# A change to a kernel

A Trainium2 kernel in raw Bass. Each change is traced through the code before it is run; then its result is given, and at the end why.

## The inputs

From the reference program:

~~~python
kernel_name = 'mk_dlrm_tower_d1_rec_r8_937e51'
~~~

The reference program's inputs, by name, type and shape:

~~~text
r_dense_features: float32 [512, 128]
ids: int32 [512, 26]
tbl_0: float32 [1250, 128]
tbl_1: float32 [1000, 128]
tbl_2: float32 [1250, 128]
tbl_3: float32 [125000, 128]
tbl_4: float32 [12500, 128]
tbl_5: float32 [1250, 128]
tbl_6: float32 [1000, 128]
tbl_7: float32 [1000, 128]
tbl_8: float32 [12500, 128]
tbl_9: float32 [12500, 128]
tbl_10: float32 [1000, 128]
tbl_11: float32 [1250, 128]
tbl_12: float32 [12500, 128]
tbl_13: float32 [1000, 128]
tbl_14: float32 [12500, 128]
tbl_15: float32 [1000, 128]
tbl_16: float32 [1000, 128]
tbl_17: float32 [1250, 128]
tbl_18: float32 [12500, 128]
tbl_19: float32 [12500, 128]
tbl_20: float32 [1250, 128]
tbl_21: float32 [1000, 128]
tbl_22: float32 [1000, 128]
tbl_23: float32 [12500, 128]
tbl_24: float32 [1000, 128]
tbl_25: float32 [1000, 128]
W_top1: float32 [607, 512]
b_top1: float32 [512]
W_top2: float32 [512, 256]
b_top2: float32 [256]
W_top3: float32 [256, 1]
~~~

## The kernel

This version passes the check below. Lines that stand in the diff are not repeated here, as marked.

~~~python
from contextlib import ExitStack
from itertools import combinations
import numpy as np
import concourse.bass as bass
from concourse import mybir
ALU = mybir.AluOpType
ACT = mybir.ActivationFunctionType
F32 = mybir.dt.float32
F32R = mybir.dt.float32r
I32 = mybir.dt.int32
U32 = mybir.dt.uint32
P = 128
BATCH, DIM, TABLES = 512, 128, 26
TILES = BATCH // P
FEATURES = TABLES + 1
H1, H2 = 512, 256
ROWS = [1250, 1000, 1250, 125000, 12500, 1250, 1000, 1000, 12500, 12500, 1000, 1250, 12500,
        1000, 12500, 1000, 1000, 1250, 12500, 12500, 1250, 1000, 1000, 12500, 1000, 1000]
ONEHOT = [1, 6, 7, 10, 13, 15, 16, 21, 22, 24]
GATHERED = [t for t in range(TABLES) if t not in ONEHOT]
NOH, NG = len(ONEHOT), len(GATHERED)
CHUNKS = 8
PADDED_ROWS = P * CHUNKS
PARTS = 2
SLOT_FEATURE = [0] + [1 + t for t in ONEHOT] + [1 + t for t in GATHERED]
AGAIN = [0] + [1 + NOH + g for g in range(4)]
SLOTS = FEATURES + len(AGAIN)
VECTORS = 12
SINGLES = FEATURES - 2 * VECTORS
SINGLES_AT = 3
QUADS = P // 4
UNITS = [(0, 8, 0), (8, 8, 1), (16, 8, 0), (24, 8, 1)]
REGION_BANKS = [2, 2]
BLOCKS = 3
CLASSES = VECTORS // BLOCKS
SCALAR_MOVES = (2, 3)
# ... lines 37 to 50 stand in the diff
    return sum(cast_pieces(k) for k in range(i)) + piece
def vector_of(slot):
    return SINGLES_AT + slot if slot < SINGLES else (slot - SINGLES) // 2
def plan_pairs():
    rows_of = [[f] + [FEATURES + n for n, g in enumerate(AGAIN) if g == f] for f in range(FEATURES)]
    pair_at = {}
    def place(pair, seen):
        for a, b in (pair, pair[::-1]):
            for r in rows_of[a]:
                cell = (r, vector_of(b))
                if cell in seen:
                    continue
                seen.add(cell)
                if cell not in pair_at or place(pair_at[cell][0], seen):
                    pair_at[cell] = (pair, b)
                    return True
        return False
    for pair in combinations(range(FEATURES), 2):
        assert place(pair, set())
    return pair_at
# ... lines 71 to 117 stand in the diff
            return ctx.enter_context(nc.sbuf_tensor(name, shape, dt))
        def sem(name):
            return ctx.enter_context(nc.semaphore(name))
        idx = sb("idx", [P, TILES * TABLES], I32)
        ids_in = sb("ids_in", [NOH, BATCH], I32)
        ids_r = sb("ids_r", [NOH, BATCH], F32R)
        pick = sb("pick", [NOH, NOH], F32R)
# ... lines 125 to 136 stand in the diff
        pairs = sb("pairs", [P, 2, BLOCKS, P])
        wp = sb("wp", [P, BLOCKS, H1])
        wd = sb("wd", [P, 3, H1])
        denseT = sb("denseT", [P, BATCH])
        b1_sb = sb("b1_sb", [P, H1 // P])
        w2_sb = sb("w2_sb", [P, H1 // P, H2])
        b2_bc = sb("b2_bc", [P, H2])
        w3_bc = sb("w3_bc", [P, H2])
        h1T = sb("h1T", [P, 2, H1 // P, P])
        h2 = sb("h2", [P, H2])
# ... lines 147 to 153 stand in the diff
        ids_loaded = sem("ids_loaded")
# ... lines 155 to 162 stand in the diff
        w2_loaded = sem("w2_loaded")
        b2_loaded = sem("b2_loaded")
        w3_loaded = sem("w3_loaded")
        rows_in = [[sem(f"rows_in{p}_{g}") for g in range(len(GROUPS))] for p in range(TILES)]
        last_row_in = [[sem(f"last_row_in{p}_{g}") for g in range(len(GROUPS))] for p in range(TILES)]
        ident_zeroed = sem("ident_zeroed")
        ident_ready = sem("ident_ready")
        row_ready = sem("row_ready")
        minus_row_ready = sem("minus_row_ready")
        odd_overlaid = sem("odd_overlaid")
        wd_summed = sem("wd_summed")
        distance_ready = sem("distance_ready")
        onehots_ready = {"scalar": sem("onehots_by_scalar"), "vector": sem("onehots_by_vector")}
        high_ready = sem("high_ready")
        parts_ready = sem("parts_ready")
        bank_full = sem("bank_full")
        freed = {"scalar": sem("freed_by_scalar"), "vector": sem("freed_by_vector")}
        gram_full = sem("gram_full")
        base_copied = sem("base_copied")
# ... lines 182 to 193 stand in the diff
            def load_table(i):
                if i >= 3:
# ... lines 196 to 209 stand in the diff
            sp.dma_start(w2_sb[:], w2).then_inc(w2_loaded, 16)
            sp.dma_start(b2_bc[:], b2.broadcast_to([P, H2])).then_inc(b2_loaded, 16)
            sp.dma_start(w3_bc[:], w3.broadcast_to([P, H2])).then_inc(w3_loaded, 16)
            sp.wait_ge(y_turned, 1)
            sp.dma_start(out.rearrange("(t p) o -> t (p o)", t=TILES), y_rows[:]).then_inc(y_stored, 16)
            sp.wait_ge(y_stored, 16)
        @block.gpsimd
        def _(pool):
            nc.gpsimd.memset(ident[:], 0.0).then_inc(ident_zeroed, 1)
            pool.wait_ge(ident_zeroed, 1)
            nc.gpsimd.affine_select(out=ident[:], in_=ident[:], compare_op=ALU.not_equal, fill=1.0, base=0,
                                    pattern=[[-1, P]], channel_multiplier=1).then_inc(ident_ready, 1)
            nc.gpsimd.iota(row[:], [[1, CHUNKS]], base=0, channel_multiplier=CHUNKS,
                           allow_small_or_imprecise_dtypes=True).then_inc(row_ready, 1)
            nc.gpsimd.iota(minus_row[:], [[-1, CHUNKS]], base=0, channel_multiplier=-CHUNKS,
# ... lines 225 to 237 stand in the diff
                    if t >= SHORT_RUNS_FROM or g % 2:
                        pool.wait_ge(rows_in[t][g], 16 * (len(group) - 1))
        def unit_columns(s, slots, vectors):
            _, t, u = s
            first_quad, quads, region = UNITS[u]
            return (stage[:, t % 2, :, vectors, first_quad:first_quad + quads],
                    gram[region][:, 0:quads, 0:4 * FEATURES].rearrange("p q (j c) -> p j c q", j=4)[:, :, slots, :])
        def overlay_mask(columns, quads):
            n = columns.stop - columns.start
            return overlaid[:, columns].unsqueeze(1).unsqueeze(3).broadcast_to([P, 4, n, quads])
# ... lines 248 to 253 stand in the diff
            return chunks[:n - SCALAR_CHUNKS], chunks[n - SCALAR_CHUNKS:]
# ... lines 255 to 292 stand in the diff
                    act.wait_ge(table_loaded[i], 16)
                    if i >= 2:
                        act.wait_ge(bank_full, USE[("onehot", i - 2)] + 1)
                    c = cast_columns(i, piece)
                    nc.scalar.copy(parts[:, i % 2, 0, c], table[:, i % 3, c]).then_inc(high_ready, 1)
# ... lines 298 to 309 stand in the diff
                                             scale=-1.0).then_inc(onehots_ready["scalar"], 1)
                elif s[0] == "gram":
                    n = len(UNITS) * s[1] + s[2]
                    act.wait_ge(gram_full, n + 1)
                    t, u = s[1:]
                    if t >= 2 and u == 0:
# ... lines 316 to 329 stand in the diff
                        act.wait_ge(bank_full, USE[("layer2", s[1] - 2)] + 1)
                    for dst, src, bias in hidden(s):
# ... lines 332 to 353 stand in the diff
                    dve.wait_ge(high_ready, cast_number(i, piece) + 1)
                    c = cast_columns(i, piece)
                    nc.vector.tensor_tensor(parts[:, i % 2, 1, c], table[:, i % 3, c],
                                            parts[:, i % 2, 0, c].bitcast(F32), ALU.subtract).then_inc(parts_ready, 1)
                elif s[0] == "mark":
                    _, i, half = s
                    if half == 0:
                        dve.wait_ge(bcast_full, i + 1)
                    chunks = half_chunks(half)[0]
                    c = slice(chunks[0], chunks[-1] + 1)
                    nc.vector.tensor_tensor(
                        onehot[:, i % 2, c, :],
                        bcast_bank(i, "vector").unsqueeze(1).broadcast_to([P, len(chunks), BATCH]),
                        row[:, c].unsqueeze(2).broadcast_to([P, len(chunks), BATCH]), ALU.is_equal
                    ).then_inc(onehots_ready["vector"], 1)
                elif s[0] == "gram":
                    n = len(UNITS) * s[1] + s[2]
                    if n == 0:
                        dve.wait_ge(masks_loaded, 16)
                    t, u = s[1:]
                    dve.wait_ge(base_copied, n + 1)
                    quads = UNITS[u][1]
                    dst, src = unit_columns(s, slice(SINGLES + 1, FEATURES, 2), slice(0, VECTORS))
                    nc.vector.copy_predicated(dst, overlay_mask(slice(0, VECTORS), quads), src).then_inc(odd_overlaid, 1)
                    dve.wait_ge(odd_overlaid, n + 1)
# ... lines 379 to 392 stand in the diff
                        dve.wait_ge(bank_full, USE[("layer2", s[1] - 2)] + 1)
                    for dst, src, bias in hidden(s):
                        last = nc.vector.tensor_scalar(dst, src, bias, 0.0, ALU.add, ALU.max)
                    last.then_inc(freed["vector"], 1)
                elif s[0] == "layer2":
                    t = s[1]
                    if t == 0:
                        dve.wait_ge(b2_loaded, 16)
# ... lines 401 to 460 stand in the diff
                    last.then_inc(bank_full, 1)
                elif s[0] == "group":
                    _, t, g = s
# ... lines 464 to 477 stand in the diff
                        pe.wait_ge(staged, earlier[-1] + 1)
                    for q in range(quads):
                        quad = xT[:, t, first_quad + q, :, :]
                        last = nc.tensor.matmul(gram[region][:, q, 0:4 * FEATURES], quad, quad[:, :, 0:FEATURES],
                                                start=True, stop=True)
                    last.then_inc(gram_full, 1)
                elif s[0] == "layer1":
# ... lines 485 to 491 stand in the diff
                    for n in range(H1 // P // HALVES):
                        h = slice((half * (H1 // P // HALVES) + n) * P, (half * (H1 // P // HALVES) + n + 1) * P)
                        to = dst[:, n * P:(n + 1) * P]
                        nc.tensor.matmul(to, wd[:, 2, h], denseT[:, t * P:(t + 1) * P], start=True, stop=False)
                        for r in range(BLOCKS):
                            last = nc.tensor.matmul(to, wp[:, r, h], pairs[:, t % 2, r, :],
                                                    start=False, stop=(r == BLOCKS - 1))
                    last.then_inc(bank_full, 1)
                elif s[0] == "layer2":
                    t = s[1]
                    if t == 0:
                        pe.wait_ge(w2_loaded, 16)
# ... lines 504 to 510 stand in the diff
                elif s[0] == "turn":
                    pe.wait_ge(y_ready, TILES)
                    nc.tensor.matmul(dst[0:TILES, 0:P], y[:], ident[:], start=True, stop=True).then_inc(bank_full, 1)
def pair_rows():
    first = np.cumsum([0] + [FEATURES - 1 - f for f in range(FEATURES - 1)])
    rows = np.full((P, BLOCKS), -1)
    for (r, m), (pair, _) in PAIR_AT.items():
        lo, hi = sorted(SLOT_FEATURE[slot] for slot in pair)
        rows[32 * (m // BLOCKS) + r, m % BLOCKS] = DIM + first[lo] + hi - lo - 1
    assert sorted(rows[rows >= 0]) == list(range(DIM, DIM + FEATURES * (FEATURES - 1) // 2))
    return rows
def overlay_masks():
    slots = list(range(SINGLES + 1, FEATURES, 2)) + list(range(SINGLES))
    masks = np.zeros((SLOTS, len(slots)), np.int32)
    for (r, m), (_, column) in PAIR_AT.items():
        if column in slots:
            masks[r, slots.index(column)] = 1
    return np.tile(masks, (4, 1))
def kernel(**inputs):
    import concourse.bacc as bacc
    from concourse.bass_utils import run_bass_kernel_spmd
    w1 = np.asarray(inputs["W_top1"])
    ids = np.asarray(inputs["ids"])
    rows = pair_rows()
# ... lines 535 to 544 stand in the diff
        "w_dense_a": w1[:DIM],
        "w_dense_b": w1[-DIM:],
        "b1": np.asarray(inputs["b_top1"]).reshape(H1 // P, P).T,
        "w2": np.asarray(inputs["W_top2"]).reshape(H1 // P, P, H2).transpose(1, 0, 2),
        "b2": np.asarray(inputs["b_top2"]).reshape(1, H2),
        "w3": np.asarray(inputs["W_top3"]).reshape(1, H2),
    }
    arrays = {f"in_{k}": np.ascontiguousarray(v) for k, v in arrays.items()}
    nc = bacc.Bacc("TRN2", target_bir_lowering=False, num_devices=1)
# ... lines 554 to 559 stand in the diff
~~~

## The check

Each version is built for the chip and then run in the instruction-level simulator with its race detector on. The run must end, and the outputs must be finite and agree with the reference within bounds. A version can fail by a data race, a semaphore race, a deadlock, NaN or inf, wrong values, a read of memory that it has not written, or a refusal by the build. The simulator fills memory that was never written with NaN and refuses most reads of bytes that still belong to an earlier tile. The race detector takes semaphore waits and drains, with what follows from them, as order. Queue order serves between TensorE's matmuls and transposes, except in the row-tile case below; on another engine it does not order a compute instruction's write after an earlier compute instruction's read, whatever the distance. It also counts as data races, when nothing orders them, two engines on one PSUM bank and 32-partition quadrant, reads included; two matmuls from different row tiles of one tiling mode into one bank and quadrant; and two Pool instructions in which different Q7 cores both read or both write the same 16 partitions, the cores being counted from each operand's start partition. A wait on an engine's compute instruction covers its earlier compute instructions. Most reads of SBUF or PSUM bytes last written under another tensor's name are refused, padding included.

## Change 1, to the kernel above

~~~diff
--- before.py
+++ after.py
@@ -37,14 +37,16 @@
 GROUP = 4
 GROUPS = [list(range(g, min(g + GROUP, NG))) for g in range(0, NG, GROUP)]
 RING = 4
-GROUP_BEHIND = {1: 1, 2: 1, 3: 1, 4: 1, 6: 1, 7: 1, 8: 1, 9: 1}
-WARM_UP = 9
+GROUP_BEHIND = {1: 1, 3: 1, 5: 1, 7: 1}
+WARM_UP = 7
 HALVES = 2
 SPREAD_REGION = {"vector": 0, "scalar": 1}
+EARLY_REGION = 1
+SCALAR_SPREADS = 2
 SCALAR_CHUNKS = 1
 FILL = 10
-GATHER_TILES = 3
 SHORT_RUNS_FROM = 2
+LATE_TILE = TILES - 1
 def cast_pieces(i):
     return HALVES if i == 0 else 1
 def cast_number(i, piece):
@@ -71,47 +73,81 @@
 PAIR_AT = plan_pairs()
 def plan_steps():
     groups = [("group", t, g) for t in range(TILES) for g in range(len(GROUPS))]
-    def take(t, n):
-        out = [x for x in groups[:n] if x[1] <= t]
-        del groups[:len(out)]
+    def take(n):
+        out = groups[:n]
+        del groups[:n]
         return out
-    steps = [("bcast", 0), ("mark", 0, 0), ("cast", 0, 0), ("low", 0, 0), ("mark", 0, 1), ("cast", 0, 1), ("low", 0, 1)]
+    steps = [("bcast", 0), ("cast", 0, 0), ("mark", 0, 0), ("low", 0, 0), ("cast", 0, 1), ("mark", 0, 1), ("low", 0, 1)]
     steps += [("cast", 1, 0), ("bcast", 1), ("mark", 1, 0), ("low", 1, 0), ("mark", 1, 1)]
     for i in range(NOH):
         n = i + 2
         if n < NOH:
-            steps += [("cast", n, 0), ("onehot", i), ("bcast", n), ("mark", n, 0), ("low", n, 0), ("mark", n, 1)]
-        else:
-            steps.append(("onehot", i))
+            steps.append(("cast", n, 0))
+        steps.append(("onehot", i))
+        if i % 2:
+            steps.append(("pair", i // 2))
+        if i == NOH - 1:
+            steps.append(("pair_rest", i // 2))
+        if n < NOH:
+            steps += [("bcast", n), ("mark", n, 0), ("low", n, 0), ("mark", n, 1)]
         if i == 0:
             steps.append(("dense",))
-        steps += take(TILES, GROUP_BEHIND.get(i, 0))
+        steps += take(GROUP_BEHIND.get(i, 0))
+    def gram(t, u):
+        return [("gram", t, u)]
     def grams(t):
         return [("gram", t, u) for u in range(len(UNITS))]
+    def moves(t, parts=range(4)):
+        return [("moves", t, j) for j in parts]
     def layer1(t):
         return [("layer1", t, 0), ("layer1", t, 1)]
-    steps += take(1, 2 * len(GROUPS)) + grams(0) + grams(1)
-    steps += layer1(0) + take(2, 4) + [("layer2", 0)] + grams(2)
-    steps += take(3, 2) + layer1(1) + take(3, 1) + [("layer2", 1)] + take(3, 1) + grams(3)
-    steps += layer1(2) + [("layer1", 3, 0), ("layer2", 2), ("layer1", 3, 1), ("layer2", 3)]
-    return steps + [("turn",)]
+    steps += gram(0, 0) + take(2) + gram(0, 1) + take(1) + gram(0, 2) + take(1) + gram(0, 3) + [("sum",)]
+    steps += gram(1, 0) + moves(0, [0, 1]) + gram(1, 1) + moves(0, [2]) + gram(1, 2) + moves(0, [3]) + gram(1, 3)
+    steps += moves(1) + layer1(0) + take(4) + [("layer2", 0)] + grams(2)
+    steps += take(2) + moves(2) + layer1(1) + take(1) + [("layer2", 1), ("layer1", 2, 0)] + take(1)
+    steps += [("group_rest", *steps[-1][1:]), ("layer1", 2, 1)] + grams(3) + moves(3)
+    return steps + [("layer2", 2)] + layer1(3) + [("layer2", 3), ("turn",)]
 STEPS = plan_steps()
-def plan_ring():
-    number, emptied_by = {}, {}
-    for s in STEPS:
-        if s[0] not in ("bcast", "cast", "low", "mark", "gram"):
-            number[s] = len(number)
-            emptied_by[s] = "scalar"
-            if s[0] == "layer2" or (s[0] == "layer1" and s[2] == 1):
-                emptied_by[s] = "vector"
-            if s[0] == "group" and (s[2] == 0 or (s[1] > 1 and s[2] == 2)):
-                emptied_by[s] = "vector"
-    return number, emptied_by
-USE, EMPTIED_BY = plan_ring()
-USES = sorted(USE, key=USE.get)
-def emptied(engine, last_use):
-    return sum(EMPTIED_BY[s] == engine for s in USES[:last_use + 1])
-def build(nc, dense, masks, ids_cols, ids_rows, tables, w_pairs, w_dense_a, w_dense_b, b1, w2, b2, w3, out):
+USES = [s for s in STEPS if s[0] in ("onehot", "group", "layer1", "layer2", "turn")]
+USE = {s: n for n, s in enumerate(USES)}
+LAST_PAIR = ("pair", NOH // 2 - 1)
+LAST_GROUP = ("group", LATE_TILE, len(GROUPS) - 1)
+def evicted_by(s):
+    if s[0] == "pair_rest":
+        return ("vector",)
+    if s[0] in ("dense", "pair", "group_rest", "turn"):
+        return ("scalar",)
+    if s[0] == "group":
+        return ("vector",) if s[1] > 1 and s[2] in (0, 2) else ("scalar",)
+    if s[0] == "layer1":
+        return ("vector",) if s[2] == 1 else ("scalar",)
+    return ("vector",) if s[0] == "layer2" else ()
+EVICTIONS = {engine: [s for s in STEPS if engine in evicted_by(s)] for engine in ("scalar", "vector")}
+def evictions_until(engine, s):
+    return EVICTIONS[engine].index(s) + 1
+def early_group(s):
+    return s[0] == "group" and s[1] == 0
+def plan_banks():
+    bank_of, ring = {}, 0
+    for s in USES:
+        if early_group(s):
+            bank_of[s] = ("early", s[2] % 2)
+        else:
+            bank_of[s] = ("ring", ring % RING)
+            ring += 1
+    emptied_by, holder = {}, {}
+    for s in USES:
+        if bank_of[s] in holder:
+            before = holder[bank_of[s]]
+            if before[0] == "onehot":
+                before = ("pair", before[1] // 2)
+            if before in (LAST_PAIR, LAST_GROUP):
+                before = (f"{before[0]}_rest", *before[1:])
+            emptied_by[s] = before
+        holder[bank_of[s]] = s
+    return bank_of, emptied_by
+BANK_OF, FREED_WITH = plan_banks()
+def build(nc, dense_t, masks, ids_cols, ids_rows, tables, w_pairs, w_dense_a, w_dense_b, b1, w2, b2, w3, out):
     ctx = ExitStack()
     with ctx:
         def sb(name, shape, dt=F32):
@@ -125,12 +161,13 @@
         row = sb("row", [P, CHUNKS])
         minus_row = sb("minus_row", [P, CHUNKS])
         ident = sb("ident", [P, P])
-        dense_sb = sb("dense_sb", [P, TILES, DIM])
-        gath = sb("gath", [P, GATHER_TILES, NG, DIM])
+        warm = sb("warm", [P, 2])
+        gath = sb("gath", [P, LATE_TILE, NG, DIM])
         xT = sb("xT", [P, TILES, QUADS, 4, SLOTS])
         table = sb("table", [P, 3, CHUNKS * DIM])
         parts = sb("parts", [P, 2, PARTS, CHUNKS * DIM], F32R)
         distance = sb("distance", [P, 2, BATCH])
+        ids_bc = sb("ids_bc", [P, 2, BATCH], I32)
         onehot = sb("onehot", [P, 2, CHUNKS, BATCH], F32R)
         overlaid = sb("overlaid", [P, VECTORS + SINGLES], I32)
         stage = sb("stage", [P, 2, 4, VECTORS, QUADS])
@@ -147,7 +184,7 @@
         h2w = sb("h2w", [P, H2])
         y = sb("y", [P, TILES])
         y_rows = sb("y_rows", [TILES, P])
-        bank = [ctx.enter_context(nc.psum_tensor(f"bank{i}", [P, 512], F32)) for i in range(RING)]
+        bank = [ctx.enter_context(nc.psum_tensor(f"bank{i}", [P, 2, 512], F32)) for i in range(RING // 2)]
         gram = [ctx.enter_context(nc.psum_tensor(f"gram{i}", [P, 4 * banks, P], F32))
                 for i, banks in enumerate(REGION_BANKS)]
         idx_loaded = sem("idx_loaded")
@@ -155,8 +192,10 @@
         ids_rounded = sem("ids_rounded")
         pick_ready = sem("pick_ready")
         bcast_full = sem("bcast_full")
+        ids_bc_loaded = [sem(f"ids_bc_loaded{i}") for i in range(NOH)]
         table_loaded = [sem(f"table_loaded{i}") for i in range(NOH)]
-        dense_loaded = sem("dense_loaded")
+        denseT_loaded = sem("denseT_loaded")
+        warm_zeroed = sem("warm_zeroed")
         wd_loaded = sem("wd_loaded")
         wp_loaded = sem("wp_loaded")
         b1_loaded = sem("b1_loaded")
@@ -182,12 +221,21 @@
         masks_loaded = sem("masks_loaded")
         staged = sem("staged")
         moved = {"scalar": sem("moved_by_scalar"), "vector": sem("moved_by_vector")}
-        denseT_copied = sem("denseT_copied")
         h2_biased = sem("h2_biased")
         y_ready = sem("y_ready")
         y_turned = sem("y_turned")
         y_stored = sem("y_stored")
         block = ctx.enter_context(nc.Block())
+        def gathered(t, s):
+            if t < LATE_TILE:
+                return gath[:, t, s, :]
+            return table[:, s // CHUNKS, s % CHUNKS * DIM:(s % CHUNKS + 1) * DIM]
+        def bank_at(s):
+            where, n = BANK_OF[s]
+            if where == "ring":
+                return bank[n // 2][:, n % 2, :]
+            quads = BATCH // P
+            return gram[EARLY_REGION][:, n * quads:(n + 1) * quads, :].rearrange("p a b -> p (a b)")
         @block.sync
         def _(sp):
             sp.dma_start(idx[:], ids_cols).then_inc(idx_loaded, 16)
@@ -196,14 +244,21 @@
                     sp.wait_ge(parts_ready, cast_number(i - 2, 0))
                 sp.dma_start(table[:, i % 3, :], tables[ONEHOT[i]].rearrange("(p c) d -> p (c d)", c=CHUNKS)
                              ).then_inc(table_loaded[i], 16)
+            def spread_ids(i):
+                if i >= SCALAR_SPREADS + 2:
+                    sp.wait_ge(onehots_ready["scalar"], HALVES * SCALAR_CHUNKS * (i - 1))
+                sp.dma_start(ids_bc[:, i % 2, :], ids_rows[i:i + 1, :].broadcast_to([P, BATCH])
+                             ).then_inc(ids_bc_loaded[i], 16)
             load_table(0)
             load_table(1)
-            sp.dma_start(dense_sb[:], dense).then_inc(dense_loaded, 16)
+            spread_ids(2)
             load_table(2)
+            sp.dma_start(denseT[:], dense_t).then_inc(denseT_loaded, 16)
+            for i in range(3, NOH):
+                load_table(i)
+                spread_ids(i)
             sp.dma_start(wd[:, 0, :], w_dense_a).then_inc(wd_loaded, 16)
             sp.dma_start(wd[:, 1, :], w_dense_b).then_inc(wd_loaded, 16)
-            for i in range(3, NOH):
-                load_table(i)
             sp.dma_start(overlaid[:], masks).then_inc(masks_loaded, 16)
             sp.dma_start(wp[:], w_pairs).then_inc(wp_loaded, 16)
             sp.dma_start(b1_sb[:], b1).then_inc(b1_loaded, 16)
@@ -225,13 +280,13 @@
                            allow_small_or_imprecise_dtypes=True).then_inc(minus_row_ready, 1)
             pool.wait_ge(idx_loaded, 16)
             for t in range(TILES):
+                if t == LATE_TILE:
+                    pool.wait_ge(parts_ready, cast_number(NOH, 0))
                 for g, group in enumerate(GROUPS):
-                    if t >= GATHER_TILES:
-                        pool.wait_ge(bank_full, USE[("group", t - GATHER_TILES, g)] + 1)
                     for s in group:
                         landed = last_row_in if s == group[-1] else rows_in
                         nc.gpsimd.indirect_dma_start(
-                            gath[:, t % GATHER_TILES, s, :], None, tables[GATHERED[s]],
+                            gathered(t, s), None, tables[GATHERED[s]],
                             bass.IndirectOffsetOnAxis(
                                 idx[:, t * TABLES + GATHERED[s]:t * TABLES + GATHERED[s] + 1].bitcast(U32), 0),
                         ).then_inc(landed[t][g], 16)
@@ -248,6 +303,8 @@
         def bcast_bank(i, engine):
             n = BATCH // P
             return gram[SPREAD_REGION[engine]][:, i % 2 * n:i % 2 * n + n, :].rearrange("p a b -> p (a b)")
+        def scalar_ids(i):
+            return bcast_bank(i, "scalar") if i < SCALAR_SPREADS else ids_bc[:, i % 2, :]
         def half_chunks(half):
             n = CHUNKS // HALVES
             chunks = list(range(half * n, half * n + n))
@@ -255,38 +312,38 @@
         def cast_columns(i, piece):
             n = CHUNKS * DIM // cast_pieces(i)
             return slice(piece * n, piece * n + n)
-        def moves(t, classes):
+        def moves(s, classes):
+            _, t, j = s
             for k in classes:
-                for j in range(4):
-                    yield (pairs[32 * k:32 * k + 32, t % 2, :, QUADS * j:QUADS * j + QUADS],
-                           stage[32 * j:32 * j + 32, t % 2, j, BLOCKS * k:BLOCKS * k + BLOCKS, :])
-        def feature_banks(s):
-            src = bank[USE[s] % RING]
-            if s[0] != "group":
-                slots = [0, FEATURES] if s[0] == "dense" else [1 + s[1]]
-                for slot in slots:
-                    yield (xT[:, :, :, :, slot].rearrange("p t q j -> p t j q"),
-                           src[:].rearrange("p (t j q) -> p t j q", t=TILES, j=4))
-                return
+                yield (pairs[32 * k:32 * k + 32, t % 2, :, QUADS * j:QUADS * j + QUADS],
+                       stage[32 * j:32 * j + 32, t % 2, j, BLOCKS * k:BLOCKS * k + BLOCKS, :])
+        def pair_slots(s, first_tile, tiles):
+            first = 1 + 2 * s[1]
+            n = slice(first_tile * P, (first_tile + tiles) * P)
+            return (xT[:, first_tile:first_tile + tiles, :, :, first:first + 2].rearrange("p t q j s -> p (t q j) s"),
+                    bank[s[1] % (RING // 2)][:, :, n].rearrange("p s n -> p n s"))
+        def group_slots(s, first_quad, quads):
             _, t, g = s
             n = len(GROUPS[g])
             firsts = [1 + NOH + GROUPS[g][0]]
             if firsts[0] in AGAIN:
                 firsts.append(FEATURES + AGAIN.index(firsts[0]))
             for s0 in firsts:
-                yield (xT[:, t, :, :, s0:s0 + n],
-                       src[:, 0:n * P].rearrange("p (s j q) -> p q j s", s=n, j=4))
+                yield (xT[:, t, first_quad:first_quad + quads, :, s0:s0 + n].rearrange("p q j s -> p (q j) s"),
+                       bank_at(s).rearrange("p (s n) -> p n s", s=n)[:, 4 * first_quad:4 * (first_quad + quads), :])
         def hidden(s):
             _, t, half = s
             for n in range(H1 // P // HALVES):
                 c = half * (H1 // P // HALVES) + n
-                yield h1T[:, t % 2, c, :], bank[USE[s] % RING][:, n * P:(n + 1) * P], b1_sb[:, c:c + 1]
+                yield h1T[:, t % 2, c, :], bank_at(s)[:, n * P:(n + 1) * P], b1_sb[:, c:c + 1]
         @block.scalar
         def _(act):
             act.dma_start(ids_in[:], ids_rows).then_inc(ids_loaded, 16)
+            act.wait_ge(warm_zeroed, 1)
+            nc.scalar.activation(warm[:, 1:2], warm[:, 0:1], ACT.Abs)
             act.wait_ge(minus_row_ready, 1)
             for s in STEPS:
-                if s in USE and EMPTIED_BY[s] == "scalar":
+                if s in USE and "scalar" in evicted_by(s):
                     act.wait_ge(bank_full, USE[s] + 1)
                 if s[0] == "cast":
                     _, i, piece = s
@@ -298,12 +355,15 @@
                 elif s[0] == "mark":
                     _, i, half = s
                     if half == 0:
-                        act.wait_ge(bcast_full, i + 1)
+                        if i < SCALAR_SPREADS:
+                            act.wait_ge(bcast_full, i + 1)
+                        else:
+                            act.wait_ge(ids_bc_loaded[i], 16)
                     for k, c in enumerate(half_chunks(half)[1]):
                         n = (HALVES * i + half) * SCALAR_CHUNKS + k
                         if n >= 2:
                             act.wait_ge(onehots_ready["scalar"], n - 1)
-                        nc.scalar.activation(distance[:, n % 2, :], bcast_bank(i, "scalar"), ACT.Abs,
+                        nc.scalar.activation(distance[:, n % 2, :], scalar_ids(i), ACT.Abs,
                                              bias=minus_row[:, c:c + 1]).then_inc(distance_ready, 1)
                         act.wait_ge(distance_ready, n + 1)
                         nc.scalar.activation(onehot[:, i % 2, c, :], distance[:, n % 2, :], ACT.Relu, bias=1.0,
@@ -316,14 +376,17 @@
                         act.wait_ge(moved["vector"], t - 1)
                     dst, src = unit_columns(s, slice(SINGLES, FEATURES, 2), slice(0, VECTORS))
                     nc.scalar.copy(dst, src).then_inc(base_copied, 1)
-                    if u == len(UNITS) - 1:
+                elif s[0] == "moves":
+                    _, t, j = s
+                    if j == 0:
                         if t >= 2:
                             act.wait_ge(bank_full, USE[("layer1", t - 2, 1)] + 1)
-                        act.wait_ge(staged, n + 1)
-                        for dst, src in moves(t, SCALAR_MOVES):
-                            last = nc.scalar.copy(dst, src)
+                        act.wait_ge(staged, len(UNITS) * (t + 1))
+                    for dst, src in moves(s, SCALAR_MOVES):
+                        last = nc.scalar.copy(dst, src)
+                    if j == 3:
                         last.then_inc(moved["scalar"], 1)
-                elif s[0] == "layer1" and EMPTIED_BY[s] == "scalar":
+                elif s[0] == "layer1" and "scalar" in evicted_by(s):
                     if s == ("layer1", 0, 0):
                         act.wait_ge(b1_loaded, 16)
                     if s[1] >= 2:
@@ -332,22 +395,35 @@
                         last = nc.scalar.activation(dst, src, ACT.Relu, bias=bias)
                     last.then_inc(freed["scalar"], 1)
                 elif s[0] == "turn":
-                    nc.scalar.copy(y_rows[:], bank[USE[s] % RING][0:TILES, 0:P]).then_inc(y_turned, 1)
-                elif s in USE and EMPTIED_BY[s] == "scalar":
-                    if s[0] == "dense":
-                        nc.scalar.copy(denseT[:], bank[USE[s] % RING][:]).then_inc(denseT_copied, 1)
-                    for dst, src in feature_banks(s):
+                    nc.scalar.copy(y_rows[:], bank_at(s)[0:TILES, 0:P]).then_inc(y_turned, 1)
+                elif s[0] == "dense":
+                    act.wait_ge(denseT_loaded, 16)
+                    for slot in (0, FEATURES):
+                        last = nc.scalar.copy(xT[:, :, :, :, slot].rearrange("p t q j -> p t j q"),
+                                              denseT[:].rearrange("p (t j q) -> p t j q", t=TILES, j=4))
+                    last.then_inc(freed["scalar"], 1)
+                elif s[0] == "pair":
+                    act.wait_ge(bank_full, USE[("onehot", 2 * s[1] + 1)] + 1)
+                    dst, src = pair_slots(s, 0, TILES // 2 if s == LAST_PAIR else TILES)
+                    nc.scalar.copy(dst, src).then_inc(freed["scalar"], 1)
+                elif s[0] == "group" and "scalar" in evicted_by(s):
+                    for dst, src in group_slots(s, 0, QUADS // 2 if s == LAST_GROUP else QUADS):
+                        last = nc.scalar.copy(dst, src)
+                    last.then_inc(freed["scalar"], 1)
+                elif s[0] == "group_rest":
+                    for dst, src in group_slots(LAST_GROUP, QUADS // 2, QUADS // 2):
                         last = nc.scalar.copy(dst, src)
                     last.then_inc(freed["scalar"], 1)
         @block.vector
         def _(dve):
+            nc.vector.memset(warm[:], 0.0).then_inc(warm_zeroed, 1)
             dve.wait_ge(ident_ready, 1)
             nc.vector.tensor_copy(pick[:], ident[0:NOH, 0:NOH]).then_inc(pick_ready, 1)
             dve.wait_ge(ids_loaded, 16)
             nc.vector.tensor_copy(ids_r[:], ids_in[:]).then_inc(ids_rounded, 1)
             dve.wait_ge(row_ready, 1)
             for s in STEPS:
-                if s in USE and EMPTIED_BY[s] == "vector":
+                if s in USE and "vector" in evicted_by(s):
                     dve.wait_ge(bank_full, USE[s] + 1)
                 if s[0] == "low":
                     _, i, piece = s
@@ -379,14 +455,17 @@
                     dst, src = unit_columns(s, slice(0, SINGLES), slice(SINGLES_AT, SINGLES_AT + SINGLES))
                     nc.vector.copy_predicated(dst, overlay_mask(slice(VECTORS, VECTORS + SINGLES), quads), src
                                               ).then_inc(staged, 1)
-                    if u == len(UNITS) - 1:
+                elif s[0] == "moves":
+                    _, t, j = s
+                    if j == 0:
                         if t >= 2:
                             dve.wait_ge(bank_full, USE[("layer1", t - 2, 1)] + 1)
-                        dve.wait_ge(staged, n + 1)
-                        for dst, src in moves(t, [k for k in range(CLASSES) if k not in SCALAR_MOVES]):
-                            last = nc.vector.tensor_copy(dst, src)
+                        dve.wait_ge(staged, len(UNITS) * (t + 1))
+                    for dst, src in moves(s, [k for k in range(CLASSES) if k not in SCALAR_MOVES]):
+                        last = nc.vector.tensor_copy(dst, src)
+                    if j == 3:
                         last.then_inc(moved["vector"], 1)
-                elif s[0] == "layer1" and EMPTIED_BY[s] == "vector":
+                elif s[0] == "layer1" and "vector" in evicted_by(s):
                     if s == ("layer1", 0, 1):
                         dve.wait_ge(b1_loaded, 16)
                     if s[1] >= 2:
@@ -401,60 +480,67 @@
                         dve.wait_ge(w3_loaded, 16)
                     else:
                         dve.wait_ge(y_ready, t)
-                    nc.vector.tensor_tensor(h2[:], bank[USE[s] % RING][:, 0:H2], b2_bc[:], ALU.add
+                    nc.vector.tensor_tensor(h2[:], bank_at(s)[:, 0:H2], b2_bc[:], ALU.add
                                             ).then_inc(freed["vector"], 1)
-                    dve.wait_ge(freed["vector"], emptied("vector", USE[s]))
+                    dve.wait_ge(freed["vector"], evictions_until("vector", s))
                     nc.vector.scalar_tensor_tensor(out=h2w[:], in0=h2[:], scalar=0.0, in1=w3_bc[:], op0=ALU.max,
                                                    op1=ALU.mult, accum_out=y[:, t:t + 1]).then_inc(y_ready, 1)
-                elif s in USE and EMPTIED_BY[s] == "vector":
-                    for dst, src in feature_banks(s):
+                elif s[0] == "pair_rest":
+                    dve.wait_ge(freed["scalar"], evictions_until("scalar", LAST_PAIR))
+                    dst, src = pair_slots(LAST_PAIR, TILES // 2, TILES // 2)
+                    nc.vector.tensor_copy(dst, src).then_inc(freed["vector"], 1)
+                elif s[0] == "group" and "vector" in evicted_by(s):
+                    for dst, src in group_slots(s, 0, QUADS):
                         last = nc.vector.tensor_copy(dst, src)
                     last.then_inc(freed["vector"], 1)
-                if s == ("dense",):
+                elif s[0] == "sum":
                     dve.wait_ge(wd_loaded, 32)
                     nc.vector.tensor_tensor(wd[:, 2, :], wd[:, 0, :], wd[:, 1, :], ALU.add).then_inc(wd_summed, 1)
         @block.tensor
         def _(pe):
-            def wait_emptied(last_use):
-                for engine in freed:
-                    if emptied(engine, last_use):
-                        pe.wait_ge(freed[engine], emptied(engine, last_use))
+            def wait_evicted(engine, s):
+                pe.wait_ge(freed[engine], evictions_until(engine, s))
+            def wait_slots(t, u):
+                groups = [("group", t, g) for g in range(len(GROUPS))]
+                for engine, evictions in EVICTIONS.items():
+                    last = [s for s in evictions if s[0] in ("dense", "pair") or s in groups or
+                            (s[0] == "pair_rest" and t >= TILES // 2) or
+                            (s[0] == "group_rest" and t == LATE_TILE and UNITS[u][0] >= QUADS // 2)]
+                    if last:
+                        wait_evicted(engine, last[-1])
             pe.wait_ge(ident_ready, 1)
             for _ in range(WARM_UP):
-                nc.tensor.transpose(bank[0][:, 0:P], ident[:], ident[:])
+                nc.tensor.transpose(bank[0][:, 0, 0:P], ident[:], ident[:])
             for s in STEPS:
                 if s in USE:
-                    dst = bank[USE[s] % RING]
-                    if USE[s] >= RING:
-                        wait_emptied(USE[s] - RING)
+                    dst = bank_at(s)
+                    if s in FREED_WITH:
+                        for engine in evicted_by(FREED_WITH[s]):
+                            wait_evicted(engine, FREED_WITH[s])
                 if s[0] == "bcast":
                     i = s[1]
                     if i == 0:
                         pe.wait_ge(pick_ready, 1)
                         pe.wait_ge(ids_rounded, 1)
-                    for engine in SPREAD_REGION:
+                    for engine in ("vector", "scalar") if i < SCALAR_SPREADS else ("vector",):
                         last = nc.tensor.matmul(bcast_bank(i, engine), pick[:, i:i + 1].broadcast_to([NOH, P]),
                                                 ids_r[:], start=True, stop=True)
                     last.then_inc(bcast_full, 1)
                     if i == 0:
                         for _ in range(FILL):
-                            nc.tensor.transpose(bank[0][:, 0:P], ident[:], ident[:])
-                if s[0] == "dense":
-                    pe.wait_ge(dense_loaded, 16)
-                    for t in range(TILES):
-                        last = nc.tensor.transpose(dst[:, t * P:(t + 1) * P], dense_sb[:, t, :], ident[:])
-                    last.then_inc(bank_full, 1)
-                elif s[0] == "onehot":
+                            nc.tensor.transpose(bank[0][:, 0, 0:P], ident[:], ident[:])
+                if s[0] == "onehot":
                     i = s[1]
                     for c in range(CHUNKS):
                         if c % (CHUNKS // HALVES) == 0:
                             half = HALVES * i + c // (CHUNKS // HALVES)
                             pe.wait_ge(onehots_ready["scalar"], SCALAR_CHUNKS * (half + 1))
                             pe.wait_ge(onehots_ready["vector"], half + 1)
-                            piece = min(c // (CHUNKS // HALVES), cast_pieces(i) - 1)
-                            pe.wait_ge(parts_ready, cast_number(i, piece) + 1)
+                            piece = c // (CHUNKS // HALVES)
+                            if piece < cast_pieces(i):
+                                pe.wait_ge(parts_ready, cast_number(i, piece) + 1)
                         for part in range(PARTS):
-                            last = nc.tensor.matmul(dst[:], parts[:, i % 2, part, c * DIM:(c + 1) * DIM],
+                            last = nc.tensor.matmul(dst, parts[:, i % 2, part, c * DIM:(c + 1) * DIM],
                                                     onehot[:, i % 2, c, :],
                                                     start=(c == 0 and part == 0),
                                                     stop=(c == CHUNKS - 1 and part == PARTS - 1))
@@ -464,14 +550,12 @@
                     pe.wait_ge(rows_in[t][g], 16 * (len(GROUPS[g]) - 1))
                     pe.wait_ge(last_row_in[t][g], 16)
                     for n, slot in enumerate(GROUPS[g]):
-                        last = nc.tensor.transpose(dst[:, n * P:(n + 1) * P], gath[:, t % GATHER_TILES, slot, :], ident[:])
+                        last = nc.tensor.transpose(dst[:, n * P:(n + 1) * P], gathered(t, slot), ident[:])
                     last.then_inc(bank_full, 1)
                 elif s[0] == "gram":
                     _, t, u = s
                     n = len(UNITS) * t + u
-                    if u == 0:
-                        wait_emptied(max(USE[x] for x in USE if x[0] in ("dense", "onehot") or
-                                         (x[0] == "group" and x[1] == t)))
+                    wait_slots(t, u)
                     first_quad, quads, region = UNITS[u]
                     earlier = [m for m in range(n) if UNITS[m % len(UNITS)][2] == region]
                     if earlier:
@@ -485,7 +569,7 @@
                     _, t, half = s
                     if t == 0:
                         pe.wait_ge(wd_summed, 1)
-                        pe.wait_ge(denseT_copied, 1)
+                        pe.wait_ge(denseT_loaded, 16)
                         pe.wait_ge(wp_loaded, 16)
                     for engine in moved:
                         pe.wait_ge(moved[engine], t + 1)
@@ -504,7 +588,7 @@
                     for c in range(H1 // P):
                         if c % (H1 // P // HALVES) == 0:
                             half = ("layer1", t, c // (H1 // P // HALVES))
-                            pe.wait_ge(freed[EMPTIED_BY[half]], emptied(EMPTIED_BY[half], USE[half]))
+                            wait_evicted(evicted_by(half)[0], half)
                         last = nc.tensor.matmul(dst[:, 0:H2], h1T[:, t % 2, c, :], w2_sb[:, c, :],
                                                 start=(c == 0), stop=(c == H1 // P - 1))
                     last.then_inc(bank_full, 1)
@@ -535,10 +619,10 @@
     w_pairs = np.zeros((P, BLOCKS, H1), w1.dtype)
     w_pairs[rows >= 0] = w1[rows[rows >= 0]]
     arrays = {
-        "dense": np.asarray(inputs["r_dense_features"]).reshape(TILES, P, DIM).transpose(1, 0, 2),
+        "dense_t": np.asarray(inputs["r_dense_features"]).T,
         "masks": overlay_masks(),
-        "ids_cols": ids.reshape(TILES, P, TABLES).transpose(1, 0, 2).reshape(P, TILES * TABLES),
-        "ids_rows": ids.T[ONEHOT],
+        "ids_cols": ids.reshape(TILES, 4, QUADS, TABLES).transpose(2, 1, 0, 3).reshape(P, TILES * TABLES),
+        "ids_rows": ids.T[ONEHOT].reshape(NOH, TILES, 4, QUADS).transpose(0, 1, 3, 2).reshape(NOH, BATCH),
         **{f"tbl_{t}": np.asarray(inputs[f"tbl_{t}"]) for t in GATHERED},
         **{f"tbl_{t}": np.pad(np.asarray(inputs[f"tbl_{t}"]), ((0, PADDED_ROWS - ROWS[t]), (0, 0))) for t in ONEHOT},
         "w_pairs": w_pairs,
@@ -554,6 +638,6 @@
     aps = {k[3:]: nc.dram_tensor(k, v.shape, mybir.dt.from_np(v.dtype), kind="ExternalInput").ap()
            for k, v in arrays.items()}
     out = nc.dram_tensor("out", (BATCH, 1), F32, kind="ExternalOutput").ap()
-    build(nc, aps["dense"], aps["masks"], aps["ids_cols"], aps["ids_rows"], [aps[f"tbl_{t}"] for t in range(TABLES)],
+    build(nc, aps["dense_t"], aps["masks"], aps["ids_cols"], aps["ids_rows"], [aps[f"tbl_{t}"] for t in range(TABLES)],
           aps["w_pairs"], aps["w_dense_a"], aps["w_dense_b"], aps["b1"], aps["w2"], aps["b2"], aps["w3"], out)
     return run_bass_kernel_spmd(nc, [arrays], core_ids=[0]).results[0]["out"]
~~~

### Trace

1. The diff, in order.
- Constants: `GROUP_BEHIND`, `WARM_UP`, `EARLY_REGION`, `SCALAR_SPREADS`, `LATE_TILE` (3).
- `plan_steps`: new steps pair, pair_rest, moves, group_rest and sum.
- `USES`/`EVICTIONS`/`plan_banks` replace the ring plan; tile 0 groups go to `gram[1]`.
- Buffers: `dense_sb` leaves; `warm` and `ids_bc` arrive; `bank` becomes two tensors of [P,2,512].
- Semaphores: `ids_bc_loaded[i]`, `denseT_loaded`, `warm_zeroed`.
- SP: `spread_ids`, `denseT` load, `wd` loads later.
- Pool: tile 3 gathers into `table`.
- ACT/DVE: merged pair copies, split last pair and group, separate moves.
- PE: no dense transposes, `wait_slots`, fewer broadcasts.
- Host: permuted `ids_cols`, `ids_rows`, and `dense_t`.

2. Does the sample permutation agree everywhere? `ids_cols` transposes (t,j,q) to partition 4q+j, column `t*26+table`. A gathered tile transposed by PE therefore has column 4q+j. `group_slots` writes "p q j s -> p (q j) s", index 4q+j. `ids_rows` has column 128t+4q+j and `pair_slots` uses "(t q j)". `denseT` stays natural, t,j,q, and is copied through "p t j q". `pairs` uses column 32j+q, natural, as does `denseT` in layer1. All agree.

3. Does each use read the bank it was written to? Onehots 0 to 9 take ring 0,1,2,3,0,... The four groups between them are tile 0, thus early, so the ring is not advanced. Pair k reads `bank[k % 2]`, both halves: pair 0 reads ring 0,1; pair 1 reads 2,3; pair 4 reads 0,1. Slots 1+2k and 2+2k match onehots 2k and 2k+1. Source and destination are both [P,n,2]; the Trainium skill's advanced details state that one instruction may read several PSUM banks.

4. Are early banks free? Group (0,0) writes `gram[1]` bank 0 after onehot(1). The ACT spreads 0 and 1 read banks 0 and 1; onehot(0) and onehot(1) wait `onehots_ready["scalar"]` 2 and 4, whose Relu follows the Abs reads through `distance_ready`. Group (0,2) is freed with group (0,0), scalar. gram(0,1) enters region 1 after `wait_slots(0,1)`, whose last scalar entry is group (0,3). From i=2 ACT no longer reads a spread in PSUM. Closed.

5. Are the later ring uses freed by earlier steps? After onehot 9: group(1,0..3) take 2,3,0,1; layer1(0) 2,3; group(2,*) 0,1,2,3; layer2(0) 0; group(3,0),(3,1) 1,2; layer1(1) 3,0; group(3,2) 1; layer2(1) 2; layer1(2,0) 3; group(3,3) 0; layer1(2,1) 1; layer2(2) 2; layer1(3) 3,0; layer2(3) 1; turn 2. Group(1,2) waits for pair_rest, on DVE, which itself waits for the scalar half of pair 4. That also keeps ACT and DVE off one bank together. layer1(3,1) waits for group_rest (3,3). Every freer precedes its waiter in STEPS, so no cycle appears.

6. Do counts match? Scalar evictions are dense, pair, group, group_rest and layer1 half 0, each with one `freed["scalar"]` increment; turn is last and nobody waits on `freed["scalar"]` for it. Vector: pair_rest, groups (2,0),(2,2),(3,0),(3,2), layer1 half 1, layer2, one each. `bank_full` is incremented once per member of `USES`; dense no longer increments it or holds a USE number.

7. Can gram read unwritten `xT`? For t=0 the vector list is empty, correctly: dense, pairs and groups are scalar, and pair 4 covers tiles 0,1. For t=2, vector's last is (2,2), beyond pair_rest. For t=3, u=0,1 need quads 0 to 15, the first half of (3,3); u=2,3 add group_rest.

8. The spread buffer. `spread_ids(2)` and `(3)` fill slots 0,1 freely. `spread_ids(4)` waits for 6, marks 0,1,2 complete, so slot 0 is read. `spread_ids(9)` waits for 16, marks 0 to 7. Can SP block? Table 5 follows the spread 4 wait; mark 2 on ACT precedes cast 3, while cast 5 is later, and `ids_bc_loaded[2]` was issued first. No cycle. The int32 read by ACT goes to fp32 internal; ids below 1000 are exact. ACT's removed `bcast_full` wait also ordered its write of `onehot[:, i % 2]` after onehot(i-2); cast i, earlier on ACT, still waits `bank_full` for onehot(i-2).

9. Tile 3 in `table`. Slots 0 to 15 fill `table[:,0:2]`, the same tensor name. Pool waits `parts_ready` for `cast_number(10,0)` = 11; that is low 9, the last, and each low waited on its cast, so all table reads and loads are finished. Tiles 0 to 2 have their own `gath` slots, so the removed reuse wait guarded nothing left. Group (3,g) waits its row semaphores.

10. Stage reuse with moves split. ACT's write at gram(2,0) has only `moved["vector"]` printed; is ACT's own move read ordered? PE layer1(0) waits both `moved` at 1 before grams(2), and ACT waits `gram_full`. grams(3) follow layer1(1), needing 2. moves(0) waits staged 4 while gram(1) writes slot 1; the increment sits on j=3, covering earlier copies. `pairs` reuse waits layer1(t-2,1).

11. Other new reads. `warm` is zeroed by DVE before ACT's Abs. `denseT` is loaded before the dense copy and before layer1, each waiting 16. `wd_summed` is raised in sum, before layer1(0). `h1T` of t=2,3 waits layer2(0),(1), earlier steps.

12. Space: SBUF changes by minus 2048, plus 4096, plus 8. In bytes: small inputs 5,128; gath 24,576; xT 65,536; table 12,288; parts 16,384; distance 4,096; ids_bc 4,096; onehot 32,768; overlaid 60; stage 12,288; pairs 3,072; wp and wd 12,288; denseT 2,048; weights and biases 6,160; h1T 4,096; the rest 2,584. Total 207,468, below about 212,800. PSUM: 4 banks plus 4, exactly 8.

13. Weighing: no fault was found. The riskiest access is the tile 3 gather over `table`, closed by `pool.wait_ge(parts_ready, cast_number(NOH, 0))`; next is the last pair split over two engines, closed by DVE's wait on `freed["scalar"]`. The forecast is a pass, with some doubt left for unprinted lines.

Verdict before the run: it passes the check (chance of passing: 86 in 100).

### Result

The version passed the check. It also gave the right result on a Trainium2 chip.

## Why change 1 passed

A near version failed with a data race:

~~~text
PsumBankConflict: PSUM bank conflict (core 0): Activation READ(gram0) and the earlier DVE READ(gram0) both use PSUM bank 4, partitions 0-31, and nothing orders them: the earlier instruction is DVE instruction #4 and engine Activation is only synchronized with DVE instructions through #3.
Prior Instruction I-558 : DVE TensorTensor wait:S[bcast_full]>=1 out=[dt.float32r@onehot_set:[[8192, 128], [1, 1536]]] in=[dt.float32@gram0_set:[[1024, 128], [0, 3], [1, 512]], dt.float32@row_set:[[8, 128], [1, 3], [0, 512]]] op=AluOpType.is_equal  update:S[onehots_by_vector]++1
[cut]
~~~

From that version to this one (the hunks that bear on the fault; 2 others are left out):

~~~diff
--- before.py
+++ after.py
@@ -41,5 +41,7 @@
 WARM_UP = 7
 HALVES = 2
-SPREAD_REGION, EARLY_REGION = 0, 1
+SPREAD_REGION = {"vector": 0, "scalar": 1}
+EARLY_REGION = 1
+SCALAR_SPREADS = 2
 SCALAR_CHUNKS = 1
 FILL = 10
@@ -85,4 +87,6 @@
         if i % 2:
             steps.append(("pair", i // 2))
+        if i == NOH - 1:
+            steps.append(("pair_rest", i // 2))
         if n < NOH:
             steps += [("bcast", n), ("mark", n, 0), ("low", n, 0), ("mark", n, 1)]
@@ -102,5 +106,5 @@
     steps += moves(1) + layer1(0) + take(4) + [("layer2", 0)] + grams(2)
     steps += take(2) + moves(2) + layer1(1) + take(1) + [("layer2", 1), ("layer1", 2, 0)] + take(1)
-    steps += [("layer1", 2, 1)] + grams(3) + moves(3)
+    steps += [("group_rest", *steps[-1][1:]), ("layer1", 2, 1)] + grams(3) + moves(3)
     return steps + [("layer2", 2)] + layer1(3) + [("layer2", 3), ("turn",)]
 STEPS = plan_steps()
@@ -110,7 +114,7 @@
 LAST_GROUP = ("group", LATE_TILE, len(GROUPS) - 1)
 def evicted_by(s):
-    if s in (LAST_PAIR, LAST_GROUP):
-        return ("scalar", "vector")
-    if s[0] in ("dense", "pair", "turn"):
+    if s[0] == "pair_rest":
+        return ("vector",)
+    if s[0] in ("dense", "pair", "group_rest", "turn"):
         return ("scalar",)
     if s[0] == "group":
@@ -160,4 +168,5 @@
         parts = sb("parts", [P, 2, PARTS, CHUNKS * DIM], F32R)
         distance = sb("distance", [P, 2, BATCH])
+        ids_bc = sb("ids_bc", [P, 2, BATCH], I32)
         onehot = sb("onehot", [P, 2, CHUNKS, BATCH], F32R)
         overlaid = sb("overlaid", [P, VECTORS + SINGLES], I32)
@@ -184,4 +193,5 @@
         pick_ready = sem("pick_ready")
         bcast_full = sem("bcast_full")
+        ids_bc_loaded = [sem(f"ids_bc_loaded{i}") for i in range(NOH)]
         table_loaded = [sem(f"table_loaded{i}") for i in range(NOH)]
         denseT_loaded = sem("denseT_loaded")
@@ -235,12 +245,19 @@
                 sp.dma_start(table[:, i % 3, :], tables[ONEHOT[i]].rearrange("(p c) d -> p (c d)", c=CHUNKS)
                              ).then_inc(table_loaded[i], 16)
+            def spread_ids(i):
+                if i >= SCALAR_SPREADS + 2:
+                    sp.wait_ge(onehots_ready["scalar"], HALVES * SCALAR_CHUNKS * (i - 1))
+                sp.dma_start(ids_bc[:, i % 2, :], ids_rows[i:i + 1, :].broadcast_to([P, BATCH])
+                             ).then_inc(ids_bc_loaded[i], 16)
             load_table(0)
             load_table(1)
+            spread_ids(2)
+            load_table(2)
             sp.dma_start(denseT[:], dense_t).then_inc(denseT_loaded, 16)
-            load_table(2)
+            for i in range(3, NOH):
+                load_table(i)
+                spread_ids(i)
             sp.dma_start(wd[:, 0, :], w_dense_a).then_inc(wd_loaded, 16)
             sp.dma_start(wd[:, 1, :], w_dense_b).then_inc(wd_loaded, 16)
-            for i in range(3, NOH):
-                load_table(i)
             sp.dma_start(overlaid[:], masks).then_inc(masks_loaded, 16)
             sp.dma_start(wp[:], w_pairs).then_inc(wp_loaded, 16)
@@ -284,7 +301,9 @@
             n = columns.stop - columns.start
             return overlaid[:, columns].unsqueeze(1).unsqueeze(3).broadcast_to([P, 4, n, quads])
-        def bcast_bank(i):
+        def bcast_bank(i, engine):
             n = BATCH // P
-            return gram[SPREAD_REGION][:, i % 2 * n:i % 2 * n + n, :].rearrange("p a b -> p (a b)")
+            return gram[SPREAD_REGION[engine]][:, i % 2 * n:i % 2 * n + n, :].rearrange("p a b -> p (a b)")
+        def scalar_ids(i):
+            return bcast_bank(i, "scalar") if i < SCALAR_SPREADS else ids_bc[:, i % 2, :]
         def half_chunks(half):
             n = CHUNKS // HALVES
@@ -337,10 +356,13 @@
                     _, i, half = s
                     if half == 0:
-                        act.wait_ge(bcast_full, i + 1)
+                        if i < SCALAR_SPREADS:
+                            act.wait_ge(bcast_full, i + 1)
+                        else:
+                            act.wait_ge(ids_bc_loaded[i], 16)
                     for k, c in enumerate(half_chunks(half)[1]):
                         n = (HALVES * i + half) * SCALAR_CHUNKS + k
                         if n >= 2:
                             act.wait_ge(onehots_ready["scalar"], n - 1)
-                        nc.scalar.activation(distance[:, n % 2, :], bcast_bank(i), ACT.Abs,
+                        nc.scalar.activation(distance[:, n % 2, :], scalar_ids(i), ACT.Abs,
                                              bias=minus_row[:, c:c + 1]).then_inc(distance_ready, 1)
                         act.wait_ge(distance_ready, n + 1)
@@ -389,4 +411,8 @@
                         last = nc.scalar.copy(dst, src)
                     last.then_inc(freed["scalar"], 1)
+                elif s[0] == "group_rest":
+                    for dst, src in group_slots(LAST_GROUP, QUADS // 2, QUADS // 2):
+                        last = nc.scalar.copy(dst, src)
+                    last.then_inc(freed["scalar"], 1)
         @block.vector
         def _(dve):
@@ -414,5 +440,5 @@
                     nc.vector.tensor_tensor(
                         onehot[:, i % 2, c, :],
-                        bcast_bank(i).unsqueeze(1).broadcast_to([P, len(chunks), BATCH]),
+                        bcast_bank(i, "vector").unsqueeze(1).broadcast_to([P, len(chunks), BATCH]),
                         row[:, c].unsqueeze(2).broadcast_to([P, len(chunks), BATCH]), ALU.is_equal
                     ).then_inc(onehots_ready["vector"], 1)
@@ -460,11 +486,10 @@
                     nc.vector.scalar_tensor_tensor(out=h2w[:], in0=h2[:], scalar=0.0, in1=w3_bc[:], op0=ALU.max,
                                                    op1=ALU.mult, accum_out=y[:, t:t + 1]).then_inc(y_ready, 1)
-                elif s == LAST_PAIR:
-                    dve.wait_ge(bank_full, USE[("onehot", 2 * s[1] + 1)] + 1)
-                    dst, src = pair_slots(s, TILES // 2, TILES // 2)
+                elif s[0] == "pair_rest":
+                    dve.wait_ge(freed["scalar"], evictions_until("scalar", LAST_PAIR))
+                    dst, src = pair_slots(LAST_PAIR, TILES // 2, TILES // 2)
                     nc.vector.tensor_copy(dst, src).then_inc(freed["vector"], 1)
                 elif s[0] == "group" and "vector" in evicted_by(s):
-                    first = QUADS // 2 if s == LAST_GROUP else 0
-                    for dst, src in group_slots(s, first, QUADS - first):
+                    for dst, src in group_slots(s, 0, QUADS):
                         last = nc.vector.tensor_copy(dst, src)
                     last.then_inc(freed["vector"], 1)
@@ -500,6 +523,8 @@
                         pe.wait_ge(pick_ready, 1)
                         pe.wait_ge(ids_rounded, 1)
-                    nc.tensor.matmul(bcast_bank(i), pick[:, i:i + 1].broadcast_to([NOH, P]), ids_r[:],
-                                     start=True, stop=True).then_inc(bcast_full, 1)
+                    for engine in ("vector", "scalar") if i < SCALAR_SPREADS else ("vector",):
+                        last = nc.tensor.matmul(bcast_bank(i, engine), pick[:, i:i + 1].broadcast_to([NOH, P]),
+                                                ids_r[:], start=True, stop=True)
+                    last.then_inc(bcast_full, 1)
                     if i == 0:
                         for _ in range(FILL):
~~~

The easiest break is two engines reading one PSUM bank. DVE and ACT both compare the spread ids, and nothing orders those compares. The PSUM page and the stated check both count read against read on one bank and quadrant.

Here PE writes two copies while `i < SCALAR_SPREADS`. DVE reads `gram[0]` and ACT reads `gram[1]`, by `gram[SPREAD_REGION[engine]]`. From i = 2, `scalar_ids` gives ACT `ids_bc` in SBUF, guarded by `ids_bc_loaded[i]`. That also leaves `gram[1]` free for the early groups.

The near version used one `bcast_bank(i)` for both engines, each waiting only on `bcast_full`. The message names a DVE TensorTensor waiting `bcast_full` >= 1, reading gram0 and updating `onehots_by_vector`. It is DVE #4, after the memset and two copies, so it is mark 0, first half. ACT was synchronized only through #3. The ACT partner is likely the first `ACT.Abs` on the same bank.

The near version also let both engines empty the halves of the last pair and last group after `bank_full` alone. Its run stopped earlier, so that conflict is not run. Now `pair_rest` waits for ACT's half through `freed["scalar"]`, and ACT does both halves of the last group.

The trace in hindsight. Step 5 closed the split last pair. Step 4 followed the spread banks but only against PE's later write; no step asked whether ACT and DVE read one spread bank together, which is the near version's fault. Steps 4 and 8 do give the facts that exclude it from i = 2.

Step 4 is false in "whose last scalar entry is group (0,3)": for `wait_slots(0,1)` the last scalar entry is `("pair", 4)`, behind onehot 9, while group (0,3) comes behind onehot 7. That later wait also covers the group.

The recounts of ring slots, semaphore values and 207,468 bytes hold. The pass settles the doubt about unprinted lines for the check, and the separate chip run gave the right result.

To carry over. When a change lets ACT and DVE share work on one PSUM result, check each pair of reads on the same bank and quadrant for a semaphore between the engines; both waiting on the producer does not order them.
